# A change to a kernel

A Trainium2 kernel in raw Bass for eight cores. Each change is traced through the code before it is run; then its result is given, and at the end why.

## The inputs

From the reference program:

~~~python
kernel_name = 'mk_sandwich_d1_jaxref_2048_9138f5'
~~~

The reference program's inputs, by name, type and shape, before any split over the cores:

~~~text
L0_attn_hidden_states: float32 [4, 2048, 2048]
L0_attn_wq_a: float32 [2048, 64]
L0_attn_q_a_norm_w: float32 [64]
L0_attn_wq_b: float32 [64, 2048]
L0_attn_wkv_a: float32 [2048, 128]
L0_attn_kv_a_norm_w: float32 [64]
L0_attn_wkv_b: float32 [64, 2048]
L0_attn_wo: float32 [1024, 2048]
L0_ffn_W: float32 [2048, 2048]
L0_ffn_b: float32 [2048]
L0_ffn_lora_A: float32 [8, 16, 2048]
L0_ffn_lora_B: float32 [8, 2048, 16]
L0_ffn_gate_w: float32 [8, 2048]
L0_ffn_gate_b: float32 [8]
~~~

## The kernel

This version passes the check below. Parts that the changes do not touch are left out, as marked.

~~~python
import contextlib
import math
import numpy as np
import concourse.bass as bass
import concourse.mybir as mybir
from concourse.bass_utils import run_bass_kernel_spmd
F32 = mybir.dt.float32
BF16 = mybir.dt.bfloat16
AF = mybir.ActivationFunctionType
ALU = mybir.AluOpType
AX = mybir.AxisListType
D = 2048
SEQ = 2048
NB = 4
NH = 16
RT_F = 16
RT_O = 8
NQ = 1024
NE = 6
LAG = 3
NX = 5
SCALE = 128.0 ** -0.5
EPS_LN = 1e-5
EPS_RMS = 1e-6
GR = 4
NXT = 6
X_USES = []
for _rt in range(RT_F):
    if _rt >= GR and _rt % GR == 2:
        X_USES.append(("R", _rt // GR - 1))
    if _rt >= GR and _rt % GR == 3:
        X_USES += [("V", GR * (_rt // GR - 1) + i, half) for i in (0, 1) for half in (0, 1)]
    if _rt >= 2 * GR and _rt % GR == 0:
        X_USES += [("V", GR * (_rt // GR - 2) + i, half) for i in (2, 3) for half in (0, 1)]
X_USES += [("V", RT_F - 2 * GR + i, half) for i in (2, 3) for half in (0, 1)]
X_USES.append(("R", RT_F // GR - 1))
N_XA = len(X_USES)
X_USES += [("V", RT_F - GR + i, half) for i in range(GR) for half in (0, 1)]
X_AT = {use: k for k, use in enumerate(X_USES)}
def _yarn_cos_sin(seq_len=SEQ, dim=64):
    ROPE_BASE, FACTOR = 10000.0, 40.0
    BETA_FAST, BETA_SLOW = 32.0, 1.0
    ORIG_MAX, MSCALE = 4096, 0.707
    def mscale(scale, m=1.0):
        if scale <= 1:
            return 1.0
        return 0.1 * m * math.log(scale) + 1.0
    exponents = np.arange(0, dim, 2, dtype=np.float64) / dim
    freq_extra = 1.0 / ROPE_BASE ** exponents
    freq_inter = 1.0 / (FACTOR * ROPE_BASE ** exponents)
    def corr_dim(num_rot):
        return dim * math.log(ORIG_MAX / (num_rot * 2 * math.pi)) / (2 * math.log(ROPE_BASE))
# ... lines 53 to 67 left out
_PERM = np.arange(64).reshape(32, 2).T.reshape(64).copy()
_PERM_ROT = _PERM[(np.arange(64) + 32) % 64].copy()
class Ev:
    def __init__(self, st, nc, name):
        self.sem = st.enter_context(nc.semaphore(name))
        self.n = 0
    def after(self, inst):
        inst.then_inc(self.sem, 1)
        self.n += 1
        return self.n
class Stretch:
    def __init__(self, nc, at, end):
        self.nc, self.at, self.end = nc, at, end
    def take(self, name, shape, dt=BF16):
        size = int(np.prod(shape[1:])) * (4 if dt == F32 else 2)
        t = self.nc.alloc_sbuf_tensor_at(name, shape, dt, offset=self.at)
        self.at += -(-size // 32) * 32
        assert self.at <= self.end, (name, self.at, self.end)
        return t
SB_LO, SB_HI = 16512, 229344
def build_full():
    nc = bass.Bass("TRN2", target_bir_lowering=False)
    def din(name, shape):
        return nc.dram_tensor(name, shape, F32, kind="ExternalInput").ap()
# ... lines 92 to 108 left out
    out_d = nc.dram_tensor("out", [NQ, D], F32, kind="ExternalOutput").ap()
    with contextlib.ExitStack() as ST:
        E = ST.enter_context
        def sem(name):
            return E(nc.semaphore(name))
        always = Stretch(nc, SB_LO, SB_HI)
        ident_b = always.take("ident_b", [128, 128])
        ones_b = always.take("ones_b", [128, 128])
        ones_f = always.take("ones_f", [128, 1])
# ... lines 118 to 134 left out
        QX = [amem.take(f"QX{i}", [128, NQ]) for i in range(2)]
# ... lines 136 to 139 left out
        u_s = amem.take("u_s", [64, 512], F32)
        t_s = amem.take("t_s", [64, 512], F32)
        wmem = Stretch(nc, amem.at, SB_HI)
        d0 = wmem.at
        woL = [wmem.take(f"woL{p}", [128, NQ]) for p in range(8)]
        wo_b = wmem.take("wo_b", [128, 8 * D])
        Wt_sb = [wmem.take(f"Wt{t}", [128, D]) for t in range(RT_F)]
        agw_b = wmem.take("agw_b", [128, RT_F * 136])
        bcat_b = wmem.take("bcat_b", [128, D])
        one = Stretch(nc, d0, SB_HI)
        wkvbv_b = one.take("wkvbv_b", [64, NH * 64])
        sq = one.take("sq", [128, 512], F32)
        rs = one.take("rs", [128, 512], F32)
        blk_f = one.take("blk_f", [128, 128], F32)
        wqnt_b = one.take("wqnt_b", [64, NH * 64])
        wknt_b = one.take("wknt_b", [64, NH * 64])
        wqkva_b = one.take("wqkva_b", [128, RT_F * 256])
        st6 = [one.take(f"st6{i}", [128, 24], F32) for i in range(2)]
        mv = [one.take(f"mv{i}", [128, 2], F32) for i in range(2)]
        rstd = [one.take(f"rstd{i}", [128, 1], F32) for i in range(2)]
        xtmp = [one.take(f"xtmp{i}", [128, D], F32) for i in range(NXT)]
        lnb = [one.take(f"lnb{i}", [128, D]) for i in range(3)]
        slab = [one.take(f"slab{i}", [128, RT_F * 512]) for i in range(2)]
        two = Stretch(nc, a0, b0)
        xr = [two.take(f"xr{i}", [128, D], F32) for i in range(2)]
        three = Stretch(nc, b0, d0)
        xr += [three.take(f"xr{i}", [128, D], F32) for i in range(2, NX)]
        ln2b = [three.take(f"ln2b{i}", [128, D]) for i in range(2)]
        lnT2 = [three.take(f"lnT2_{i}", [128, D]) for i in range(2)]
        st6b = [three.take(f"st6b{i}", [128, 24], F32) for i in range(2)]
        st6c = [three.take(f"st6c{i}", [128, 24], F32) for i in range(2)]
        st6f = [three.take(f"st6f{i}", [128, 24], F32) for i in range(2)]
        mvb = [three.take(f"mvb{i}", [128, 2], F32) for i in range(2)]
        mvc = [three.take(f"mvc{i}", [128, 2], F32) for i in range(2)]
        mvf = [three.take(f"mvf{i}", [128, 2], F32) for i in range(2)]
        rstdb = [three.take(f"rstdb{i}", [128, 1], F32) for i in range(2)]
        rstdc = [three.take(f"rstdc{i}", [128, 1], F32) for i in range(2)]
        rstdf = [three.take(f"rstdf{i}", [128, 1], F32) for i in range(2)]
        nbw = three.take("nbw", [128, RT_O], F32)
        nbf = [three.take(f"nbf{i}", [128, 1], F32) for i in range(2)]
        nbo = [three.take(f"nbo{i}", [128, 1], F32) for i in range(2)]
# ... lines 181 to 192 left out
        psP = [PS1.enter_context(nc.psum_tensor(f"psP{i}", [128, 1024], F32)) for i in range(2)]
        psA = PS1.enter_context(nc.psum_tensor("psA", [128, 512], F32))
        psB = PS1.enter_context(nc.psum_tensor("psB", [128, 512], F32))
        psX = [PS1.enter_context(nc.psum_tensor(f"psX{i}", [128, 512], F32)) for i in range(2)]
        PS1.close()
        PS2 = contextlib.ExitStack()
        psS = [PS2.enter_context(nc.psum_tensor(f"psS{i}", [128, 1024], F32)) for i in range(2)]
        psO = [PS2.enter_context(nc.psum_tensor(f"psO{i}", [128, 512], F32)) for i in range(3)]
        psPr = PS2.enter_context(nc.psum_tensor("psPr", [128, 512], F32))
        PS2.close()
        psW = E(nc.psum_tensor("psW", [128, 2048], F32))
        psF = E(nc.psum_tensor("psF", [128, 2048], F32))
        d_small, d_rope, d_wq = sem("d_small"), sem("d_rope"), sem("d_wq")
        d_wqk, d_wkvbv, d_ident = sem("d_wqk"), sem("d_wkvbv"), sem("d_ident")
        d_rows, d_wqkva = sem("d_rows"), sem("d_wqkva")
        d_x = [sem(f"d_x{i}") for i in range(NXT)]
        d_wo, d_agw, d_bcat = sem("d_wo"), sem("d_agw"), sem("d_bcat")
        d_wt = [sem(f"d_wt{t}") for t in range(RT_F)]
        d_xr = [sem(f"d_xr{i}") for i in range(NX)]
        d_out = [sem(f"d_out{i}") for i in range(NX)]
        d_last = sem("d_last")
        p_eps, p_V1, p_blk = sem("p_eps"), sem("p_V1"), sem("p_blk")
        v_wq, v_stat, x_ln = sem("v_wq"), sem("v_stat"), sem("x_ln")
        a_lnrs, a_rstd, a_sq, a_lns, a_rs = sem("a_lnrs"), sem("a_rstd"), sem("a_sq"), sem("a_lns"), sem("a_rs")
        t_T, a_slab = sem("t_T"), sem("a_slab")
        t_PA, t_PB, t_X, x_X = sem("t_PA"), sem("t_PB"), sem("t_X"), sem("x_X")
        v_kp, v_ct, v_VL = sem("v_kp"), sem("v_ct"), sem("v_VL")
        p_row = sem("p_row")
        t_wqk, v_wqk, p_one, v_den = sem("t_wqk"), sem("v_wqk"), sem("p_one"), sem("v_den")
        v_den0 = sem("v_den0")
        t_S, t_O, t_Qa, t_Qb = sem("t_S"), sem("t_O"), sem("t_Qa"), sem("t_Qb")
        t_den, t_BC, a_exp = sem("t_den"), sem("t_BC"), sem("a_exp")
        v_qa, v_qx, v_oev, v_rec, v_wol = sem("v_qa"), sem("v_qx"), sem("v_oev"), sem("v_rec"), sem("v_wol")
        t_W, v_mvb, a_rb, v_x1 = sem("t_W"), sem("v_mvb"), sem("a_rb"), sem("v_x1")
        v_mvc, a_rc, v_ln2 = sem("v_mvc"), sem("a_rc"), sem("v_ln2")
        t_T2, a_T2, t_A, a_A = sem("t_T2"), sem("a_T2"), sem("t_A"), sem("a_A")
        v_e2, a_e2, v_xaw, t_XT, a_xaT = sem("v_e2"), sem("a_e2"), sem("v_xaw"), sem("t_XT"), sem("a_xaT")
        t_F, v_mvf, a_rf, v_nbo, v_y, a_out = sem("t_F"), sem("v_mvf"), sem("a_rf"), sem("v_nbo"), sem("v_y"), sem("a_out")
        vs = Ev(ST, nc, "v_self")
        as_ = Ev(ST, nc, "a_self")
        blk = E(nc.Block())
        @blk.sync
        def _sync(sp):
            for dst, src in ((qnw_b, qnw_d), (kvnw_b, kvnw_d), (gateb_b, gateb_d)):
                sp.dma_start(out=dst[:, :], in_=src[:, :]).then_inc(d_small, 16)
            for rt in range(RT_F):
                if rt >= NXT:
                    sp.wait_ge(x_ln, rt - NXT + 1)
                sp.dma_start(out=xtmp[rt % NXT][:, :],
                             in_=x_full[rt * 128:(rt + 1) * 128, :]).then_inc(d_x[rt % NXT], 16)
            sp.wait_ge(v_qx, 2 * NH)
            for q in range(NX):
                if q == 2:
                    sp.wait_ge(t_S, NH * RT_F)
                    sp.wait_ge(t_O, 2 * NH)
                sp.dma_start(out=xr[q][:, :],
                             in_=x_full[q * 128:(q + 1) * 128, :]).then_inc(d_xr[q], 16)
            for q in range(RT_O - 1):
                sp.wait_ge(a_out, q + 1)
                sp.dma_start(out=out_d[q * 128:(q + 1) * 128, :],
                             in_=xr[q % NX][:, :]).then_inc(d_out[q % NX], 16)
                if q + NX < RT_O:
                    sp.wait_ge(d_out[q % NX], 16 * (q // NX + 1))
                    sp.dma_start(out=xr[q % NX][:, :],
                                 in_=x_full[(q + NX) * 128:(q + NX + 1) * 128, :]).then_inc(d_xr[q % NX], 16)
            for c in range(4):
                sp.wait_ge(a_out, RT_O + c)
                sp.dma_start(out=out_d[(RT_O - 1) * 128:RT_O * 128, c * 512:(c + 1) * 512],
                             in_=xr[(RT_O - 1) % NX][:, c * 512:(c + 1) * 512]).then_inc(d_last, 16)
            for i in range(NX):
                sp.wait_ge(d_out[i], 16 * len(range(i, RT_O - 1, NX)))
            sp.wait_ge(d_last, 64)
        @blk.gpsimd
        def _pool(pl):
            pl.dma_start(out=ident_b[:, :], in_=ident_d[:, :]).then_inc(d_ident, 16)
            pl.dma_start(out=wqkva_b[:, :].rearrange("p (t c) -> p t c", c=256),
                         in_=wqkva_d.rearrange("(t p) c -> p t c", p=128)).then_inc(d_wqkva, 16)
# ... lines 270 to 290 left out
            pl.memset(wqbaug_b[0:64, NH * 192:], 0.0).then_inc(p_one, 1)
            pl.wait_ge(p_one, 4)
            for rt in range(RT_F):
                pl.memset(Vsb[rt][:, :].rearrange("p (h c) -> p h c", c=65)[:, :, 64:65],
                          1.0).then_inc(p_V1, 1)
            pl.memset(ones_b[:, :], 1.0).then_inc(p_row, 1)
            pl.memset(brow_b[:, :], 0.0).then_inc(p_row, 1)
            pl.wait_ge(p_row, 2)
            pl.dma_start(out=brow_b[0:1, :], in_=brow_d[:, :]).then_inc(d_rows, 16)
            pl.wait_ge(t_PB, RT_F // GR)
            pl.dma_start(out=wo_b[:, :].rearrange("p (t c) -> p t c", c=D),
                         in_=wo_d.rearrange("(t p) c -> p t c", p=128)).then_inc(d_wo, 16)
            for t in range(RT_F):
                pl.dma_start(out=Wt_sb[t][:, :],
                             in_=wt_d[t * 128:(t + 1) * 128, :]).then_inc(d_wt[t], 16)
            pl.dma_start(out=agw_b[:, :].rearrange("p (t c) -> p t c", c=136),
                         in_=agw_d.rearrange("(t p) c -> p t c", p=128)).then_inc(d_agw, 16)
            pl.dma_start(out=bcat_b[:, :], in_=bcat_d[:, :]).then_inc(d_bcat, 16)
        @blk.tensor
        def _tensor(te):
            def transposes(rt):
                te.wait_ge(x_ln, rt + 1)
                for half in range(2):
                    if rt >= 1:
                        te.wait_ge(a_slab, 2 * (rt - 1) + half + 1)
                    for t in range(8):
                        tt = half * 8 + t
                        mm = te.matmul(psP[half][:, t * 128:(t + 1) * 128],
                                       lnb[rt % 3][:, tt * 128:(tt + 1) * 128], ident_b[:, :],
                                       start=True, stop=True)
                    mm.then_inc(t_T, 1)
            def project(g):
                if g == 0:
                    te.wait_ge(d_wqkva, 16)
                te.wait_ge(a_slab, 2 * GR * (g + 1))
                if g >= 1:
                    te.wait_ge(a_sq, g)
                    te.wait_ge(v_ct, g)
                for ps, c, done in ((psA, 0, t_PA), (psB, 128, t_PB)):
                    for t in range(RT_F):
                        mm = te.matmul(ps[:, :], wqkva_b[:, t * 256 + c:t * 256 + c + 128],
                                       slab[g % 2][:, t * 512:(t + 1) * 512], start=(t == 0),
                                       stop=(t == RT_F - 1), skip_group_check=True)
                    mm.then_inc(done, 1)
            def wait_x(k):
                if 2 <= k < N_XA + 2:
                    te.wait_ge(x_X, k - 1)
                elif k >= N_XA + 2:
                    te.wait_ge(v_VL, k - 1 - N_XA)
            def squares(g):
                k = X_AT["R", g]
                if g == 0:
                    te.wait_ge(p_blk, 3)
                te.wait_ge(a_sq, g + 1)
                wait_x(k)
                te.matmul(psX[k % 2][:, :], blk_f[:, :], sq[:, :], start=True,
                          stop=True).then_inc(t_X, 1)
            def values(rt):
                if rt == 0:
                    te.wait_ge(d_wkvbv, 16)
                te.wait_ge(v_ct, rt // GR + 1)
                for half in range(2):
                    k = X_AT["V", rt, half]
                    wait_x(k)
                    te.matmul(psX[k % 2][:, :], cT[0:64, rt * 128:(rt + 1) * 128],
                              wkvbv_b[:, half * 512:(half + 1) * 512], start=True,
                              stop=True).then_inc(t_X, 1)
            def merge_qk():
                te.wait_ge(d_wqk, 32)
                for h in range(NH):
                    mm = te.matmul(psP[0][0:64, h * 64:(h + 1) * 64], wqnt_b[:, h * 64:(h + 1) * 64],
                                   wknt_b[:, h * 64:(h + 1) * 64], start=True, stop=True)
                mm.then_inc(t_wqk, 1)
            te.wait_ge(d_ident, 16)
            for rt in range(RT_F):
                transposes(rt)
                if rt >= 2 * GR and rt % GR == 0:
                    values(rt - 2 * GR + 2)
                    values(rt - 2 * GR + 3)
                if rt >= GR and rt % GR == 0:
                    project(rt // GR - 1)
                if rt >= GR and rt % GR == 2:
                    squares(rt // GR - 1)
                if rt >= GR and rt % GR == 3:
                    values(rt // GR * GR - GR)
                    values(rt // GR * GR - GR + 1)
            values(RT_F - GR - 2)
            values(RT_F - GR - 1)
            te.wait_ge(a_slab, 2 * RT_F)
            merge_qk()
            te.wait_ge(v_wq, 1)
            te.wait_ge(v_wqk, 1)
            te.wait_ge(p_one, 4)
            te.wait_ge(v_ct, RT_O // GR)
            for c in range(2):
                te.matmul(psP[c][:, 0:512], wqbaug_b[:, 0:128], rqT[:, c * 512:(c + 1) * 512],
                          start=True, stop=True).then_inc(t_Qa, 1)
                te.matmul(psP[c][:, 512:1024], wqbaug_b[:, 128:256], rqT[:, c * 512:(c + 1) * 512],
                          start=True, stop=True).then_inc(t_Qb, 1)
            project(RT_F // GR - 1)
            squares(RT_F // GR - 1)
            def query_a(h, c):
                mm = te.matmul(psPr[:, :], wqbaug_b[:, h * 192:h * 192 + 128],
                               rqT[:, c * 512:(c + 1) * 512], start=True, stop=True)
                if c == 1:
                    mm._wait_ge(v_qx, 2 * h + 1)
                elif h == 1:
                    mm._wait_ge(v_VL, 2 * GR)
                elif h >= 3:
                    mm._wait_ge(v_wol, 2 * (h - 2))
                elif h == 2:
                    mm._wait_ge(v_qx, 4)
                mm.then_inc(t_Qa, 1)
            def query_b(h, c):
                te.matmul(psPr[:, :], wqbaug_b[:, h * 192 + 128:h * 192 + 256],
                          rqT[:, c * 512:(c + 1) * 512], start=True,
                          stop=True).then_inc(t_Qb, 1)._wait_ge(v_qa, 2 * h + c + 1)
            def den_flip(h):
                te.wait_ge(v_den, 2 * h + 2)
                if h + 2 < NH:
                    te.wait_ge(v_qx, 2 * (h + 2) + 2)
                else:
                    te.wait_ge(v_wol, 2 * h)
                for c in range(8):
                    mm = te.matmul(psPr[:, c:c + 1], den_b[:, c * 128:(c + 1) * 128],
                                   ones_f[:, 0:1], start=True, stop=True)
                mm.then_inc(t_den, 1)
            def rec_spread(h, half):
                if half == 0:
                    te.wait_ge(v_rec, h + 1)
                else:
                    te.wait_ge(v_wol, 2 * h + 1)
                for c in range(4):
                    mm = te.matmul(psPr[:, c * 128:(c + 1) * 128],
                                   bass.AP(recT_b, 4 * half + c, [[8, 128], [0, 128]]),
                                   ident_b[:, :], start=True, stop=True)
                mm.then_inc(t_BC, 1)
            def scores(g):
                h, kt = divmod(g, RT_F)
                if kt == 0:
                    te.wait_ge(v_qx, 2 * h + 2)
                for c in range(2):
                    mm = te.matmul(psS[g % 2][:, c * 512:(c + 1) * 512],
                                   cT[:, kt * 128:(kt + 1) * 128],
                                   QX[h % 2][:, c * 512:(c + 1) * 512], start=True, stop=True)
                    if c == 0 and g >= 2:
                        mm._wait_ge(a_exp, g - 1)
                mm.then_inc(t_S, 1)
            def attend(g):
                h, kt = divmod(g, RT_F)
                for c in range(2):
                    i = 2 * h + c
                    mm = te.matmul(psO[i % 3][0:65, :], Vsb[kt][:, h * 65:(h + 1) * 65],
                                   eS[g % NE][:, c * 512:(c + 1) * 512], start=(kt == 0),
                                   stop=(kt == RT_F - 1), skip_group_check=True)
                    if kt == 0 and i >= 3:
                        mm._wait_ge(v_oev, i - 2)
                    if kt == RT_F - 1:
                        mm.then_inc(t_O, 1)
# ... lines 450 to 454 left out
            for g in range(NH * RT_F):
                h, kt = divmod(g, RT_F)
                scores(g)
                if g >= LAG:
                    attend(g - LAG)
                if h == 0 and kt in (0, 2, 3, 5):
                    values(RT_F - GR + (0, 2, 3, 5).index(kt))
                if h == 0 and kt == 11:
                    te.wait_ge(v_VL, 2 * GR)
                if h + 1 < NH:
# ... lines 465 to 482 left out
            def project_part(q, ps, c, pairs):
                for p in pairs:
                    mm = te.matmul(ps[:, c * 512:(c + 1) * 512], woL[p][:, q * 128:(q + 1) * 128],
                                   wo_b[:, p * D + c * 512:p * D + (c + 1) * 512],
                                   start=(p == 0), stop=(p == 7), skip_group_check=True)
                return mm
            def project_out(q, ps):
                for c in range(4):
                    project_part(q, ps, c, range(8)).then_inc(t_W, 1)
            def flip2(q):
                te.wait_ge(v_ln2, q + 1)
                te.wait_ge(v_x1, q + 1)
                for bi in range(4):
                    for t in range(4):
                        tt = bi * 4 + t
                        mm = te.matmul(psW[:, tt * 128:(tt + 1) * 128],
                                       ln2b[q % 2][:, tt * 128:(tt + 1) * 128], ident_b[:, :],
                                       start=True, stop=True)
                    mm.then_inc(t_T2, 1)
            def gate(q):
                for t in range(RT_F):
                    if t % 4 == 0:
                        te.wait_ge(a_T2, 4 * q + t // 4 + 1)
                    mm = te.matmul(psW[:, 0:136], lnT2[q % 2][:, t * 128:(t + 1) * 128],
                                   agw_b[:, t * 136:(t + 1) * 136], start=(t == 0),
                                   stop=(t == RT_F - 1), skip_group_check=True)
                mm.then_inc(t_A, 1)
            def feed(q, c):
                for t in range(RT_F):
                    if q == 0 and c == 0:
                        te.wait_ge(d_wt[t], 16)
                    te.matmul(psF[:, c * 512:(c + 1) * 512], lnT2[q % 2][:, t * 128:(t + 1) * 128],
                              Wt_sb[t][:, c * 512:(c + 1) * 512], start=(t == 0), stop=False,
                              skip_group_check=True)
            def flip_xa(q):
                te.wait_ge(v_xaw, q + 1)
                te.matmul(psF[:, 1536:1664], xaw[q % 2][:, :], ident_b[:, :], start=True,
                          stop=True).then_inc(t_XT, 1)
            def feed_end(q, c):
                te.matmul(psF[:, c * 512:(c + 1) * 512], xaT[q % 2][:, :],
                          bcat_b[:, c * 512:(c + 1) * 512], start=False, stop=False,
                          skip_group_check=True)
                te.matmul(psF[:, c * 512:(c + 1) * 512], ones_b[:, :],
                          brow_b[:, c * 512:(c + 1) * 512], start=False, stop=True,
                          skip_group_check=True).then_inc(t_F, 1)
            te.wait_ge(d_wo, 16)
            te.wait_ge(v_wol, 2 * (NH - 2))
# ... lines 530 to 559 left out
                    flip2(q + 1)
                feed(q, 3)
                feed_end(q, 3)
                if q + 1 < RT_O:
                    gate(q + 1)
                if q + 2 < RT_O:
                    te.wait_ge(a_A, q + 2)
                    project_out(q + 2, psW)
        @blk.scalar
        def _scalar(ac):
            def inv_std(rt):
                i2 = rt % 2
                ac.wait_ge(v_stat, rt + 1)
                if rt >= 2:
                    ac.wait_ge(x_ln, rt - 1)
                ac.activation(rstd[i2][:, :], mv[i2][:, 1:2], AF.Ln,
                              bias=eps_b[:, 0:1]).then_inc(a_lnrs, 1)
                ac.wait_ge(a_lnrs, rt + 1)
                ac.activation(rstd[i2][:, :], rstd[i2][:, :], AF.Exp,
                              scale=-0.5).then_inc(a_rstd, 1)
            def slab_out(rt):
                for half in range(2):
                    ac.wait_ge(t_T, 2 * rt + half + 1)
                    if rt >= 2 * GR and half == 0:
                        ac.wait_ge(t_PB, rt // GR - 1)
                    ac.activation(
                        slab[rt // GR % 2][:, :].rearrange("p (t r) -> p t r", r=512)[
                            :, half * 8:(half + 1) * 8, rt % GR * 128:(rt % GR + 1) * 128],
                        psP[half][:, :].rearrange("p (t r) -> p t r", r=128),
                        AF.Identity).then_inc(a_slab, 1)
            def square(g):
                own = g < RT_O // GR
                ac.wait_ge(t_PA, g + 1)
                if g >= 1:
                    ac.wait_ge(t_X, X_AT["R", g - 1] + 1)
                mm = ac.activation(sq[0:64, :], psA[0:64, :], AF.Square)
                if own:
                    ac.wait_ge(t_PB, g + 1)
                    mm = ac.activation(sq[64:128, :], psB[0:64, :], AF.Square)
                mm.then_inc(a_sq, 1)
            def inv_rms(g):
                k = X_AT["R", g]
                n = 128 if g < RT_O // GR else 64
                ac.wait_ge(t_X, k + 1)
                if g >= 1:
                    ac.wait_ge(v_ct, g)
                ac.activation(rs[0:n, :], psX[k % 2][0:n, :], AF.Ln, scale=1.0 / 64.0,
                              bias=eps_r[0:n, 0:1]).then_inc(x_X, 1)
                ac.wait_ge(x_X, k + 1)
                ac.activation(rs[0:n, :], rs[0:n, :], AF.Exp, scale=-0.5).then_inc(a_rs, 1)
            def values_out(rt):
                for half in range(2):
                    k = X_AT["V", rt, half]
                    ac.wait_ge(t_X, k + 1)
                    ac.activation(
                        Vsb[rt][:, half * 520:(half + 1) * 520].rearrange("p (h c) -> p h c", c=65)[:, :, 0:64],
                        psX[k % 2][:, :].rearrange("p (h c) -> p h c", c=64),
                        AF.Identity).then_inc(x_X, 1)
            ac.wait_ge(p_eps, 2)
            inv_std(0)
            for rt in range(RT_F):
                if rt + 1 < RT_F:
                    inv_std(rt + 1)
                if rt >= GR and rt % GR == 1:
                    square(rt // GR - 1)
                slab_out(rt)
                if rt >= 2 * GR and rt % GR == 0:
                    values_out(rt - 2 * GR + 2)
                    values_out(rt - 2 * GR + 3)
                if rt >= GR and rt % GR == 2:
                    inv_rms(rt // GR - 1)
                if rt >= GR and rt % GR == 3:
                    values_out(rt // GR * GR - GR)
                    values_out(rt // GR * GR - GR + 1)
            values_out(RT_F - GR - 2)
            values_out(RT_F - GR - 1)
            square(RT_F // GR - 1)
            inv_rms(RT_F // GR - 1)
            for g in range(NH * RT_F):
                ac.activation(eS[g % NE][:, :], psS[g % 2][:, :], AF.Exp,
                              scale=SCALE).then_inc(a_exp, 1)._wait_ge(t_S, g + 1)
            def rsd(dst, mvt):
                n = as_.after(ac.activation(dst[:, :], mvt[:, 1:2], AF.Ln, bias=eps_b[:, 0:1]))
                ac.wait_ge(as_.sem, n)
                return ac.activation(dst[:, :], dst[:, :], AF.Exp, scale=-0.5)
            def rs_wo(q):
                ac.wait_ge(v_mvb, q + 1)
                rsd(rstdb[q % 2], mvb[q % 2]).then_inc(a_rb, 1)
            def rs_ln2(q):
                ac.wait_ge(v_mvc, q + 1)
                rsd(rstdc[q % 2], mvc[q % 2]).then_inc(a_rc, 1)
            def rs_ff(q):
                ac.wait_ge(v_mvf, q + 1)
                rsd(rstdf[q % 2], mvf[q % 2]).then_inc(a_rf, 1)
            def flip2_out(q):
                if q >= 2:
                    ac.wait_ge(t_F, 4 * (q - 1))
                for bi in range(4):
                    ac.wait_ge(t_T2, 4 * q + bi + 1)
                    ac.activation(lnT2[q % 2][:, bi * 512:(bi + 1) * 512],
                                  psW[:, bi * 512:(bi + 1) * 512], AF.Identity).then_inc(a_T2, 1)
            def gate_out(q):
                ac.wait_ge(t_A, q + 1)
                if q >= 2:
                    ac.wait_ge(v_xaw, q - 1)
                ac.activation(a_sb[q % 2][:, :], psW[:, 0:136], AF.Identity).then_inc(a_A, 1)
            def gate_exp(q):
                ac.wait_ge(v_e2, q + 1)
                ac.activation(e2s[:, :], e2s[:, :], AF.Exp).then_inc(a_e2, 1)
            def xa_out(q):
                ac.wait_ge(t_XT, q + 1)
                if q >= 2:
                    ac.wait_ge(t_F, 4 * (q - 1))
                ac.activation(xaT[q % 2][:, :], psF[:, 1536:1664], AF.Identity).then_inc(a_xaT, 1)
            def shift_out(q):
                ac.wait_ge(v_nbo, q + 1)
                for c in range(4 if q == RT_O - 1 else 1):
                    cols = slice(c * 512, (c + 1) * 512) if q == RT_O - 1 else slice(0, D)
                    ac.wait_ge(v_y, q + 1 + c)
                    ac.activation(xr[q % NX][:, cols], xr[q % NX][:, cols], AF.Identity,
                                  bias=nbo[q % 2][:, 0:1]).then_inc(a_out, 1)
            rs_wo(0)
            rs_ln2(0)
# ... lines 683 to 696 left out
                    rs_wo(q + 2)
                if q + 1 < RT_O:
                    xa_out(q + 1)
                if q + 2 < RT_O:
                    rs_ln2(q + 2)
                    flip2_out(q + 2)
                    gate_out(q + 2)
        @blk.vector
        def _vector(ve):
            def ln_stats(rt):
                i2 = rt % 2
                ve.wait_ge(d_x[rt % NXT], 16 * (rt // NXT + 1))
                for i in range(4):
                    n = vs.after(ve.bn_stats(st6[i2][:, i * 6:(i + 1) * 6],
                                             xtmp[rt % NXT][:, i * 512:(i + 1) * 512]))
                ve.wait_ge(vs.sem, n)
                if rt >= 2:
                    ve.wait_ge(a_lnrs, rt - 1)
                    ve.wait_ge(x_ln, rt - 1)
                ve.bn_aggr(mv[i2][:, :], st6[i2][:, :]).then_inc(v_stat, 1)
            def norm(rt):
                i2 = rt % 2
                ve.wait_ge(a_rstd, rt + 1)
                if rt >= 3:
                    ve.wait_ge(t_T, 2 * (rt - 2))
                ve.tensor_scalar(lnb[rt % 3][:, :], xtmp[rt % NXT][:, :], mv[i2][:, 0:1],
                                 rstd[i2][:, 0:1], ALU.subtract, op1=ALU.mult).then_inc(x_ln, 1)
            def rope_keys(g):
                cols = slice(g * 512, (g + 1) * 512)
                if g == 0:
                    ve.wait_ge(d_rope, 32)
                ve.wait_ge(t_PB, g + 1)
                if g >= 1:
                    ve.wait_ge(v_kp, g)
                ve.tensor_tensor(u_s[:, :], psA[64:128, :], cosk_b[:, cols], ALU.mult)
                n = vs.after(ve.tensor_tensor(t_s[:, :], psB[64:128, :], sink_b[:, cols], ALU.mult))
                ve.wait_ge(vs.sem, n)
                ve.tensor_tensor(cT[64:128, cols], u_s[:, :], t_s[:, :], ALU.add).then_inc(v_kp, 1)
            def latents(g):
                cols = slice(g * 512, (g + 1) * 512)
                if g == 0:
                    ve.wait_ge(d_small, 48)
                ve.wait_ge(a_rs, g + 1)
                if g < RT_O // GR:
                    ve.tensor_tensor(rqT[0:64, cols], psB[0:64, :], rs[64:128, :], ALU.mult)
                ve.scalar_tensor_tensor(cT[0:64, cols], psA[0:64, :], kvnw_b[:, 0:1], rs[0:64, :],
                                        ALU.mult, ALU.mult).then_inc(v_ct, 1)
            wq3 = wqbaug_b[0:64, 0:NH * 192].rearrange("p (h c) -> p h c", c=192)
            ln_stats(0)
            for rt in range(RT_F):
                if rt + 1 < RT_F:
                    ln_stats(rt + 1)
                if rt >= GR and rt % GR == 3:
                    latents(rt // GR - 1)
                norm(rt)
                if rt >= GR and rt % GR == 1:
                    rope_keys(rt // GR - 1)
                if rt == GR:
                    ve.wait_ge(d_wq, 16)
                    ve.wait_ge(d_small, 48)
                    ve.tensor_scalar(wq3[:, :, 64:192], wq3[:, :, 64:192], qnw_b[:, 0:1], None,
                                     ALU.mult).then_inc(v_wq, 1)
            ve.memset(den_b[:, :], 0.0).then_inc(v_den0, 1)
            ve.wait_ge(t_wqk, 1)
            ve.tensor_scalar(wq3[:, :, 0:64], psP[0][0:64, :].rearrange("p (h c) -> p h c", c=64),
                             qnw_b[:, 0:1], None, ALU.mult).then_inc(v_wqk, 1)
            def query_a(h, c):
                cols = slice(c * 512, (c + 1) * 512)
                ve.wait_ge(t_Qa, 2 * h + c + 1)
                if h >= 2 and c == 0:
                    ve.wait_ge(t_S, (h - 1) * RT_F)
                ve.tensor_copy(QX[h % 2][0:64, cols], psPr[0:64, :])
                ve.tensor_tensor(u_s[:, :], psPr[64:128, :], cosk_b[:, cols],
                                 ALU.mult).then_inc(v_qa, 1)
            def query_b(h, c):
                cols = slice(c * 512, (c + 1) * 512)
                ve.wait_ge(t_Qb, 2 * h + c + 1)
                n = vs.after(ve.tensor_tensor(t_s[:, :], psPr[0:64, :], sink_b[:, cols], ALU.mult))
                ve.wait_ge(vs.sem, n)
                ve.tensor_tensor(QX[h % 2][64:128, cols], u_s[:, :], t_s[:, :],
                                 ALU.add).then_inc(v_qx, 1)
            def heads_evict(h, c):
                i = 2 * h + c
                ve.wait_ge(t_O, i + 1)
                if h >= 1:
                    ve.wait_ge(v_wol, 2 * (h - 1) + c + 1)
                ve.tensor_copy(O_s[:, c * 512:(c + 1) * 512],
                               psO[i % 3][0:65, :]).then_inc(v_oev, 1)
            def den_split(h, c):
                cols = slice(c * 512, (c + 1) * 512)
                ve.wait_ge(v_oev, 2 * h + c + 1)
                if h >= 1:
                    ve.wait_ge(t_den, h)
                n = vs.after(ve.tensor_copy(den_b[0:1, cols], O_s[64:65, cols]))
                ve.wait_ge(vs.sem, n)
                ve.tensor_tensor(den_b[32:33, cols], O_s[64:65, cols], den_b[0:1, cols],
                                 ALU.subtract).then_inc(v_den, 1)
            def inverse(h):
                ve.wait_ge(t_den, h + 1)
                with nc.allow_low_precision(reason="1/denom stored bf16 for the broadcast matmul"):
                    ve.reciprocal(recT_b[:, :], psPr[:, 0:8]).then_inc(v_rec, 1)
            def heads_out(h, c):
                p, ph = h // 2, h % 2
                cols = slice(c * 512, (c + 1) * 512)
                ve.wait_ge(v_oev, 2 * h + 2)
                ve.wait_ge(t_BC, 2 * h + c + 1)
                ve.tensor_tensor(woL[p][ph * 64:(ph + 1) * 64, cols], O_s[0:64, cols],
                                 psPr[0:64, :], ALU.mult).then_inc(v_wol, 1)
            ve.wait_ge(v_kp, RT_F // GR - 1)
            for c in range(2):
                cols = slice(c * 512, (c + 1) * 512)
                ve.wait_ge(t_Qb, c + 1)
                ve.tensor_copy(QX[0][0:64, cols], psP[c][0:64, 0:512])
                ve.tensor_tensor(u_s[:, :], psP[c][64:128, 0:512], cosk_b[:, cols],
                                 ALU.mult).then_inc(v_qa, 1)
                n = vs.after(ve.tensor_tensor(t_s[:, :], psP[c][0:64, 512:1024], sink_b[:, cols],
                                              ALU.mult))
                ve.wait_ge(vs.sem, n)
                ve.tensor_tensor(QX[0][64:128, cols], u_s[:, :], t_s[:, :],
# ... lines 816 to 820 left out
            for rt in range(RT_F - GR, RT_F):
                for half in range(2):
                    k = X_AT["V", rt, half]
                    ve.wait_ge(t_X, k + 1)
                    ve.tensor_copy(
                        Vsb[rt][:, half * 520:(half + 1) * 520].rearrange("p (h c) -> p h c", c=65)[:, :, 0:64],
                        psX[k % 2][:, :].rearrange("p (h c) -> p h c", c=64)).then_inc(v_VL, 1)
            ve.wait_ge(v_den0, 1)
# ... lines 829 to 851 left out
            def wo_stats(q, ps, c):
                ve.wait_ge(t_W, 4 * q + c + 1)
                return vs.after(ve.bn_stats(st6b[q % 2][:, c * 6:(c + 1) * 6],
                                            ps[:, c * 512:(c + 1) * 512]))
            def wo_mean(q, n):
                ve.wait_ge(vs.sem, n)
                ve.bn_aggr(mvb[q % 2][:, :], st6b[q % 2][:, :]).then_inc(v_mvb, 1)
            def wo_add(q, ps):
# ... lines 860 to 862 left out
                ve.scalar_tensor_tensor(xq[:, :], ps[:, :], rstdb[q % 2][:, 0:1], xq[:, :],
                                        ALU.mult, ALU.add).then_inc(v_x1, 1)
                ve.wait_ge(v_x1, q + 1)
                for c in range(4):
# ... lines 867 to 870 left out
                ve.scalar_tensor_tensor(nbw[:, q:q + 1], mvb[q % 2][:, 0:1], -1.0,
                                        rstdb[q % 2][:, :], ALU.mult, ALU.mult)
            def ln2(q):
                ve.wait_ge(a_rc, q + 1)
                if q >= 2:
                    ve.wait_ge(t_T2, 4 * (q - 1))
                ve.tensor_scalar(ln2b[q % 2][:, :], xr[q % NX][:, :], mvc[q % 2][:, 0:1],
                                 rstdc[q % 2][:, 0:1], ALU.subtract, op1=ALU.mult).then_inc(v_ln2, 1)
            def gate_a(q):
                ve.wait_ge(a_A, q + 1)
                n = vs.after(ve.tensor_tensor(lg[:, :], a_sb[q % 2][:, 128:136], gateb_b[:, :],
                                              ALU.add))
                ve.wait_ge(vs.sem, n)
                n = vs.after(ve.max(m8[:, :], lg[:, :]))
                ve.wait_ge(vs.sem, n)
                ve.tensor_tensor(e2s[:, :], m8[:, 1:2], m8[:, 0:1], ALU.subtract).then_inc(v_e2, 1)
            def gate_b(q):
                ve.wait_ge(a_e2, q + 1)
# ... lines 889 to 891 left out
                ve.wait_ge(vs.sem, n)
                n = vs.after(ve.tensor_tensor(g2[:, :], e2s[:, :], g1[:, :], ALU.mult))
                ve.wait_ge(vs.sem, n)
                n = vs.after(ve.tensor_tensor(gd[:, :], g1[:, :], g2[:, :], ALU.subtract))
                ve.wait_ge(vs.sem, n)
                ve.tensor_scalar(w8a[:, :], lg[:, :], m8[:, 0:1], gd[:, 0:1], ALU.is_ge, op1=ALU.mult)
                n = vs.after(ve.tensor_scalar(w8[:, :], lg[:, :], m8[:, 1:2], g2[:, 0:1], ALU.is_ge,
                                              op1=ALU.mult))
                ve.wait_ge(vs.sem, n)
                n = vs.after(ve.tensor_tensor(w8[:, :], w8[:, :], w8a[:, :], ALU.add))
# ... lines 902 to 904 left out
                ve.tensor_tensor(xaw[q % 2][:, :].rearrange("p (a b) -> p a b", a=8),
                                 a_sb[q % 2][:, 0:128].rearrange("p (a b) -> p a b", a=8),
                                 bass.AP(w8, 0, [[8, 128], [1, 8], [0, 16]]),
                                 ALU.mult).then_inc(v_xaw, 1)
            def ff_stats(q, c):
                ve.wait_ge(t_F, 4 * q + c + 1)
                return vs.after(ve.bn_stats(st6f[q % 2][:, c * 6:(c + 1) * 6],
                                            psF[:, c * 512:(c + 1) * 512]))
            def ff_mean(q, n):
                ve.wait_ge(vs.sem, n)
                ve.bn_aggr(mvf[q % 2][:, :], st6f[q % 2][:, :]).then_inc(v_mvf, 1)
            def ff_add(q):
# ... lines 917 to 920 left out
                n = vs.after(ve.scalar_tensor_tensor(nbf[q % 2][:, :], mvf[q % 2][:, 0:1], -1.0,
                                                     rstdf[q % 2][:, :], ALU.mult, ALU.mult))
                for c in range(4 if q == RT_O - 1 else 1):
                    cols = slice(c * 512, (c + 1) * 512) if q == RT_O - 1 else slice(0, D)
                    ve.scalar_tensor_tensor(xq[:, cols], psF[:, cols], rstdf[q % 2][:, 0:1],
                                            xq[:, cols], ALU.mult, ALU.add).then_inc(v_y, 1)
                    if c == 0:
                        ve.wait_ge(vs.sem, n)
# ... lines 929 to 960 left out
def make_in_maps(ins):
# ... lines 962 to 969 left out
    W = np.asarray(ins["L0_ffn_W"], dtype=np.float32)
# ... lines 971 to 1003 left out
    for c in range(8):
        b, half = c // 2, c % 2
        order = np.arange(SEQ) if half == 0 else np.r_[NQ:SEQ, 0:NQ]
        m = dict(shared)
        m["x_full"] = np.ascontiguousarray(hs[b][order])
# ... lines 1009 to 1012 left out
def kernel(**ins):
    in_maps = make_in_maps(ins)
    nc = build_full()
    res = run_bass_kernel_spmd(nc, in_maps, core_ids=list(range(8)))
    out = np.empty((NB, SEQ, D), np.float32)
    for c in range(8):
        b, half = c // 2, c % 2
        out[b, half * NQ:(half + 1) * NQ, :] = np.asarray(res.results[c]["out"])
    return out
~~~

## The check

Each version is built for the chip and then run in the instruction-level simulator with its race detector on. The run must end, and the outputs must be finite and agree with the reference within bounds. A version can fail by a data race, a semaphore race, a deadlock, NaN or inf, wrong values, a read of memory that it has not written, or a refusal by the build. The simulator fills memory that was never written with NaN and refuses most reads of bytes that still belong to an earlier tile. The race detector takes semaphore waits and drains, with what follows from them, as order. Queue order serves between TensorE's matmuls and transposes, except in the row-tile case below; on another engine it does not order a compute instruction's write after an earlier compute instruction's read, whatever the distance. It also counts as data races, when nothing orders them, two engines on one PSUM bank and 32-partition quadrant, reads included; two matmuls from different row tiles of one tiling mode into one bank and quadrant; and two Pool instructions in which different Q7 cores both read or both write the same 16 partitions, the cores being counted from each operand's start partition. A wait on an engine's compute instruction covers its earlier compute instructions. Most reads of SBUF or PSUM bytes last written under another tensor's name are refused, padding included.

## Change 1, to the kernel above

~~~diff
--- before.py
+++ after.py
@@ -157,6 +157,7 @@
         st6 = [one.take(f"st6{i}", [128, 24], F32) for i in range(2)]
         mv = [one.take(f"mv{i}", [128, 2], F32) for i in range(2)]
         rstd = [one.take(f"rstd{i}", [128, 1], F32) for i in range(2)]
+        nbias = [one.take(f"nbias{i}", [128, 1], F32) for i in range(2)]
         xtmp = [one.take(f"xtmp{i}", [128, D], F32) for i in range(NXT)]
         lnb = [one.take(f"lnb{i}", [128, D]) for i in range(3)]
         slab = [one.take(f"slab{i}", [128, RT_F * 512]) for i in range(2)]
@@ -214,7 +215,8 @@
         p_eps, p_V1, p_blk = sem("p_eps"), sem("p_V1"), sem("p_blk")
         v_wq, v_stat, x_ln = sem("v_wq"), sem("v_stat"), sem("x_ln")
         a_lnrs, a_rstd, a_sq, a_lns, a_rs = sem("a_lnrs"), sem("a_rstd"), sem("a_sq"), sem("a_lns"), sem("a_rs")
-        t_T, a_slab = sem("t_T"), sem("a_slab")
+        d_T = sem("d_T")
+        v_nb = sem("v_nb")
         t_PA, t_PB, t_X, x_X = sem("t_PA"), sem("t_PB"), sem("t_X"), sem("x_X")
         v_kp, v_ct, v_VL = sem("v_kp"), sem("v_ct"), sem("v_VL")
         p_row = sem("p_row")
@@ -235,11 +237,21 @@
         def _sync(sp):
             for dst, src in ((qnw_b, qnw_d), (kvnw_b, kvnw_d), (gateb_b, gateb_d)):
                 sp.dma_start(out=dst[:, :], in_=src[:, :]).then_inc(d_small, 16)
-            for rt in range(RT_F):
-                if rt >= NXT:
-                    sp.wait_ge(x_ln, rt - NXT + 1)
+            def load(rt):
                 sp.dma_start(out=xtmp[rt % NXT][:, :],
                              in_=x_full[rt * 128:(rt + 1) * 128, :]).then_inc(d_x[rt % NXT], 16)
+            for rt in range(NXT):
+                load(rt)
+            for rt in range(RT_F):
+                sp.wait_ge(x_ln, rt + 1)
+                if rt >= 2 * GR:
+                    sp.wait_ge(t_PB, rt // GR - 1)
+                sp.dma_start_transpose(
+                    out=slab[rt // GR % 2][:, :].rearrange("p (t r) -> p t r", r=512)[
+                        :, :, rt % GR * 128:(rt % GR + 1) * 128],
+                    in_=lnb[rt % 3][:, :]).then_inc(d_T, 16)
+                if rt + NXT < RT_F:
+                    load(rt + NXT)
             sp.wait_ge(v_qx, 2 * NH)
             for q in range(NX):
                 if q == 2:
@@ -308,21 +320,10 @@
             pl.dma_start(out=bcat_b[:, :], in_=bcat_d[:, :]).then_inc(d_bcat, 16)
         @blk.tensor
         def _tensor(te):
-            def transposes(rt):
-                te.wait_ge(x_ln, rt + 1)
-                for half in range(2):
-                    if rt >= 1:
-                        te.wait_ge(a_slab, 2 * (rt - 1) + half + 1)
-                    for t in range(8):
-                        tt = half * 8 + t
-                        mm = te.matmul(psP[half][:, t * 128:(t + 1) * 128],
-                                       lnb[rt % 3][:, tt * 128:(tt + 1) * 128], ident_b[:, :],
-                                       start=True, stop=True)
-                    mm.then_inc(t_T, 1)
             def project(g):
                 if g == 0:
                     te.wait_ge(d_wqkva, 16)
-                te.wait_ge(a_slab, 2 * GR * (g + 1))
+                te.wait_ge(d_T, 16 * GR * (g + 1))
                 if g >= 1:
                     te.wait_ge(a_sq, g)
                     te.wait_ge(v_ct, g)
@@ -363,7 +364,6 @@
                 mm.then_inc(t_wqk, 1)
             te.wait_ge(d_ident, 16)
             for rt in range(RT_F):
-                transposes(rt)
                 if rt >= 2 * GR and rt % GR == 0:
                     values(rt - 2 * GR + 2)
                     values(rt - 2 * GR + 3)
@@ -376,7 +376,6 @@
                     values(rt // GR * GR - GR + 1)
             values(RT_F - GR - 2)
             values(RT_F - GR - 1)
-            te.wait_ge(a_slab, 2 * RT_F)
             merge_qk()
             te.wait_ge(v_wq, 1)
             te.wait_ge(v_wqk, 1)
@@ -577,16 +576,13 @@
                 ac.wait_ge(a_lnrs, rt + 1)
                 ac.activation(rstd[i2][:, :], rstd[i2][:, :], AF.Exp,
                               scale=-0.5).then_inc(a_rstd, 1)
-            def slab_out(rt):
-                for half in range(2):
-                    ac.wait_ge(t_T, 2 * rt + half + 1)
-                    if rt >= 2 * GR and half == 0:
-                        ac.wait_ge(t_PB, rt // GR - 1)
-                    ac.activation(
-                        slab[rt // GR % 2][:, :].rearrange("p (t r) -> p t r", r=512)[
-                            :, half * 8:(half + 1) * 8, rt % GR * 128:(rt % GR + 1) * 128],
-                        psP[half][:, :].rearrange("p (t r) -> p t r", r=128),
-                        AF.Identity).then_inc(a_slab, 1)
+            def norm(rt):
+                i2 = rt % 2
+                ac.wait_ge(v_nb, rt + 1)
+                if rt >= 3:
+                    ac.wait_ge(d_T, 16 * (rt - 2))
+                ac.activation(lnb[rt % 3][:, :], xtmp[rt % NXT][:, :], AF.Identity,
+                              bias=nbias[i2][:, 0:1], scale=rstd[i2][:, 0:1]).then_inc(x_ln, 1)
             def square(g):
                 own = g < RT_O // GR
                 ac.wait_ge(t_PA, g + 1)
@@ -617,12 +613,13 @@
                         AF.Identity).then_inc(x_X, 1)
             ac.wait_ge(p_eps, 2)
             inv_std(0)
+            norm(0)
             for rt in range(RT_F):
                 if rt + 1 < RT_F:
                     inv_std(rt + 1)
+                    norm(rt + 1)
                 if rt >= GR and rt % GR == 1:
                     square(rt // GR - 1)
-                slab_out(rt)
                 if rt >= 2 * GR and rt % GR == 0:
                     values_out(rt - 2 * GR + 2)
                     values_out(rt - 2 * GR + 3)
@@ -714,13 +711,13 @@
                     ve.wait_ge(a_lnrs, rt - 1)
                     ve.wait_ge(x_ln, rt - 1)
                 ve.bn_aggr(mv[i2][:, :], st6[i2][:, :]).then_inc(v_stat, 1)
-            def norm(rt):
+            def norm_bias(rt):
                 i2 = rt % 2
                 ve.wait_ge(a_rstd, rt + 1)
-                if rt >= 3:
-                    ve.wait_ge(t_T, 2 * (rt - 2))
-                ve.tensor_scalar(lnb[rt % 3][:, :], xtmp[rt % NXT][:, :], mv[i2][:, 0:1],
-                                 rstd[i2][:, 0:1], ALU.subtract, op1=ALU.mult).then_inc(x_ln, 1)
+                if rt >= 2:
+                    ve.wait_ge(x_ln, rt - 1)
+                ve.scalar_tensor_tensor(nbias[i2][:, :], mv[i2][:, 0:1], -1.0, rstd[i2][:, :],
+                                        ALU.mult, ALU.mult).then_inc(v_nb, 1)
             def rope_keys(g):
                 cols = slice(g * 512, (g + 1) * 512)
                 if g == 0:
@@ -748,7 +745,7 @@
                     ln_stats(rt + 1)
                 if rt >= GR and rt % GR == 3:
                     latents(rt // GR - 1)
-                norm(rt)
+                norm_bias(rt)
                 if rt >= GR and rt % GR == 1:
                     rope_keys(rt // GR - 1)
                 if rt == GR:
~~~

### Trace

1. The diff, in order.
 - `nbias`: two [128,1] F32 tiles taken after `rstd` in `one`, so `xtmp`, `lnb` and `slab` move up.
 - Semaphores: `t_T` and `a_slab` go, `d_T` and `v_nb` come.
 - `_sync`: six `xtmp` loads first. Then, per rt, a wait on `x_ln`, a wait on `t_PB` from rt 8, a DMA transpose `lnb[rt % 3]` -> `slab[rt // 4 % 2]` with `d_T` +16, and load rt+6.
 - `_tensor`: `transposes` goes; `project(g)` waits on `d_T` at 64(g+1); the `a_slab` wait before `merge_qk` goes.
 - `_scalar`: `slab_out` goes; a new `norm(rt)` writes `lnb`; it is called for 0 before the loop and for rt+1 at the head of trip rt.
 - `_vector`: `norm` becomes `norm_bias`, which writes `nbias` and increments `v_nb`, in the same place in the loop.

2. `nbias` space. Each tile takes 32 bytes, 64 in all. The `one` stretch comes to 18944 (weights, `sq`, `rs`, `blk_f`) + 384 (small tiles, with `nbias`) + 49152 + 12288 + 32768 = 113536 bytes from `d0`. `wmem` from the same `d0` takes 16384 + 32768 + 65536 + 4352 + 4096 = 123136 and already fits. The weight loads over this area wait for `t_PB` at 4, and project(3) needs every transpose. Space closes.

3. Transpose layout. The old path gave `slab[p, t, r] = lnb[r, t*128+p]`. The new output view is [128, 16, 128], and the input is [128, 2048] bf16. The Trainium skill asks for an HWDGE issuer, a 2-byte dtype, an SBUF destination and a partition count that is a multiple of 16; SP, BF16, SBUF and 128 meet these. Column offsets are multiples of 256 bytes. How the builder folds 2048 columns into (t, p) does not appear in the code, so no fault rests on it. All transposes are issued from SP, so there is a single transposing stream.

4. Arithmetic of the normalisation. `nbias = mv * -1.0 * rstd`, then `Identity(scale*x + bias)` gives (x − mean)·rstd, as before. `nbias[i2]` has `x_ln >= rt-1` before its rewrite, and norm(rt-2) is its last reader. ScalarE reads its own `rstd`: `v_nb >= rt+1` follows `norm_bias`, which waited for `a_rstd >= rt+1`. `inv_std(rt)` still waits for `x_ln >= rt-1` before it overwrites `rstd`. These closures hold.

5. `d_T` as a counter. Are the increments told apart? `norm(3)` waits `d_T >= 16`, meaning that transpose 0 has finished reading `lnb[0]`. SP issues transposes 0, 1 and 2 after `x_ln` 1, 2 and 3, with no wait for an earlier transpose. All three can be in flight, each adding to `d_T` engine by engine. The Trainium skill's DMA page says that two DMAs in flight on one semaphore let a partial total be met by the later one's early completions. So 16 can be made of increments from 0, 1 and 2 together. `project(0)` waiting for 64 has the same weakness against transposes 4 and 5. This is a possible semaphore race, dependent on transposes overlapping in flight. The passing code keeps `d_x` per slot where loads overlap.

6. First trips across ScalarE and VectorE. Scalar: `inv_std(0)`, `norm(0)` waiting `v_nb >= 1`. Vector: `ln_stats(0)`, `ln_stats(1)`, `norm_bias(0)` raising `v_nb` to 1. `ln_stats(2)` wants `x_ln >= 1` from `norm(0)` and `a_lnrs >= 1`; both come. Scalar trip 0 does `inv_std(1)` (`v_stat` 2, given by `ln_stats(1)`) and `norm(1)`, which needs `norm_bias(1)` on vector trip 1. The early trips proceed.

7. Middle trips. On vector trip 5, `norm_bias(5)` comes first, then `rope_keys(0)` waits `t_PB >= 1`. `project(0)` needs four transposes, of tiles 0 to 3, which are supplied. Scalar trip 5 does `inv_std(6)`, then `norm(6)` waiting `v_nb >= 7`. Vector trip 6 does `ln_stats(7)` (`x_ln >= 6`, from `norm(5)`), then `norm_bias(6)`, giving `v_nb` = 7. Then `norm(6)` runs, and `square(0)` raises `a_sq` to 1. TensorE `squares(0)` can run and raise `t_X`.

8. Scalar trip 6 against vector trip 7. Scalar trip 6 calls `inv_std(7)`, which has `v_stat >= 8` from `ln_stats(7)`, then `norm(7)`, whose first line is `ac.wait_ge(v_nb, rt + 1)`, value 8. Only after that does `rt % GR == 2` reach `inv_rms(0)`, the sole source of `a_rs` = 1.
 Vector trip 7 calls `ln_stats(8)`: `d_x[2]` at 32 is satisfied by load(8), issued after transpose 2; `a_lnrs >= 7` and `x_ln >= 7` have come from tile 6. Then, since 7 % 4 == 3, `latents(0)` runs before `norm_bias(7)`. Its line is `ve.wait_ge(a_rs, g + 1)`, value 1. `norm_bias(7)`, which would make `v_nb` 8, stands behind it.

9. Does any other increment break that circle? `v_nb` is incremented only in `norm_bias`, once per tile, so seven calls leave it at 7. `a_rs` is incremented only in `inv_rms`, first called on scalar trip 6, after `norm(7)`. Both engines wait in program order. In the old code, scalar trip 6 needed only `inv_std(7)` and `slab_out(6)`, while the normalisation of tile 7 sat on VectorE behind `latents(0)`; ScalarE did not depend on it before `inv_rms(0)`. The circle is new and independent of timing: ScalarE at `v_nb >= 8`, VectorE at `a_rs >= 1`.

10. Remaining places. SP's `t_PB` gate at rt 8 (value 1) is met by `project(0)`; SP then blocks at `x_ln >= 8`. Removing the `a_slab` wait before `merge_qk` leaves `psP` with no earlier transposes to evict, so that place closes. No unseen line enters the circle: every line of `norm`, `inv_rms`, `latents`, `norm_bias` and both loops is printed.

11. Ranking. The shared `d_T` is a real weakness, and its first wait, at tile 3, lies before the stall; whether the detector stops there depends on overlap in flight. The circle of steps 8 and 9 is certain on every schedule. The forecast is that the run stops with ScalarE and VectorE waiting on each other at tile 7; the semaphore race is the second candidate.

Verdict before the run: it deadlocks (chance of passing: 2 in 100).

### Result

The version failed with a semaphore race.

~~~text
SemaphoreRace: Activation (I-3265) waits for semaphore $155 d_T >= 16, which can be met by SP (I-198) (incremented it to 16) and also by SP (I-201) (incremented it to 32): on hardware the wait may pass after either.
~~~

## Trying a fix

Step 5 found it: ScalarE's wait in norm(3), d_T >= 16, is reachable through SP's overlapping transposes I-198 and I-201; project shares the weakness. One semaphore per lnb slot cures both. Steps 8 and 9's circle also needs norm_bias placed before latents.

~~~diff
--- before.py
+++ after.py
@@ -216,5 +216,5 @@
         v_wq, v_stat, x_ln = sem("v_wq"), sem("v_stat"), sem("x_ln")
         a_lnrs, a_rstd, a_sq, a_lns, a_rs = sem("a_lnrs"), sem("a_rstd"), sem("a_sq"), sem("a_lns"), sem("a_rs")
-        d_T = sem("d_T")
+        d_T = [sem(f"d_T{i}") for i in range(3)]
         v_nb = sem("v_nb")
         t_PA, t_PB, t_X, x_X = sem("t_PA"), sem("t_PB"), sem("t_X"), sem("x_X")
@@ -250,5 +250,5 @@
                     out=slab[rt // GR % 2][:, :].rearrange("p (t r) -> p t r", r=512)[
                         :, :, rt % GR * 128:(rt % GR + 1) * 128],
-                    in_=lnb[rt % 3][:, :]).then_inc(d_T, 16)
+                    in_=lnb[rt % 3][:, :]).then_inc(d_T[rt % 3], 16)
                 if rt + NXT < RT_F:
                     load(rt + NXT)
@@ -324,5 +324,6 @@
                 if g == 0:
                     te.wait_ge(d_wqkva, 16)
-                te.wait_ge(d_T, 16 * GR * (g + 1))
+                for i in range(3):
+                    te.wait_ge(d_T[i], 16 * len(range(i, GR * (g + 1), 3)))
                 if g >= 1:
                     te.wait_ge(a_sq, g)
@@ -581,5 +582,5 @@
                 ac.wait_ge(v_nb, rt + 1)
                 if rt >= 3:
-                    ac.wait_ge(d_T, 16 * (rt - 2))
+                    ac.wait_ge(d_T[rt % 3], 16 * (rt // 3))
                 ac.activation(lnb[rt % 3][:, :], xtmp[rt % NXT][:, :], AF.Identity,
                               bias=nbias[i2][:, 0:1], scale=rstd[i2][:, 0:1]).then_inc(x_ln, 1)
@@ -744,7 +745,7 @@
                 if rt + 1 < RT_F:
                     ln_stats(rt + 1)
+                norm_bias(rt)
                 if rt >= GR and rt % GR == 3:
                     latents(rt // GR - 1)
-                norm_bias(rt)
                 if rt >= GR and rt % GR == 1:
                     rope_keys(rt // GR - 1)
~~~

On each slot, transpose rt is issued after norm(rt), which waited for transpose rt-3, so every uncounted increment follows the counted ones. project(3) waits for 96, 80 and 80, all 16 transposes. With norm_bias(7) ahead of latents(0), ScalarE reaches inv_rms(0), and tiles 11 and 15 close alike. Two more semaphores are needed. The remaining risk is the column order of the DMA transpose, which could give wrong values once the run ends. Chance of passing: 80 in 100.

The patched version passed the check.

The pass bears out both halves together: neither the split of `d_T` nor the reordered `norm_bias` was run alone, so the circle was never seen as a deadlock. The patched version was not run on a chip. The patch cures the race. It keeps the DMA transposes and the ScalarE `norm`, and adds no wait against another tile's slot; it gives up only `latents` running ahead of `norm_bias`. The column order feared in the forecast passed the check.

## Why change 1 failed

A count below the total, shared by DMAs in flight, names none of them. The Trainium skill's DMA page gives the mechanism: engines finish independently, so a later DMA's early completions can fill the count. Before the change TensorE read `lnb` and signalled `t_T` from its matmuls; no DMA counted there. On a chip, `norm(3)` could rewrite `lnb[0]` while transpose 0 still reads it. For the circle: in-order engines need each signal placed ahead of any wait that depends on it.

The trace in hindsight. Step 5 reached the cause, including the tile-3 wait; step 11 ranked it wrongly. It said that whether the detector stops "depends on overlap in flight", and step 5 had likewise made the race depend on that overlap. The check goes by order from semaphore waits, and nothing that precedes transposes 1 and 2 waits on `d_T`, so the ambiguity holds on every schedule. It also precedes the tile-7 stall, as step 11 itself noted.

The circle of steps 8 and 9 recounts correctly, but it was never run, because the race came first. The patched version lacks it: `norm_bias(rt)` moves ahead of `latents`, and `norm(rt + 1)` stays where the change put it.

Step 10 has a small slip: SP blocks in trip 7 at `x_ln >= 8`, so it never reaches the `t_PB` gate of trip 8.

To carry over. When DMAs replace compute work behind one counting semaphore, check whether a second DMA can be issued before the first is waited for. If so, a wait below the total in flight is a semaphore race whatever the timing, and it outranks a deadlock that lies later.
